# A change to a kernel

A Trainium2 kernel in raw Bass. Each change is traced through the code before it is run; then its result is given, and at the end why.

## The inputs

From the reference program:

~~~python
kernel_name = 'mk_flamingo_gated_d1_seqx_r8_c8f56e'
~~~

The reference program's inputs, by name, type and shape:

~~~text
x: float32 [4, 512, 128]
ctx_1024: float32 [4, 77, 128]
g_xattn: float32 [1]
g_ffn: float32 [1]
L0_xattn_Wq: float32 [128, 128]
L0_xattn_bq: float32 [128]
L0_xattn_Wk: float32 [128, 128]
L0_xattn_bk: float32 [128]
L0_xattn_Wv: float32 [128, 128]
L0_xattn_bv: float32 [128]
L0_xattn_Wo: float32 [128, 128]
L0_xattn_bo: float32 [128]
L0_ffn_Wqkv: float32 [6, 128, 3072]
L0_ffn_q_scale: float32 [6, 64]
L0_ffn_k_scale: float32 [6, 64]
L0_ffn_Wo: float32 [6, 1024, 128]
L0_ffn_ln_g: float32 [6, 128]
L0_ffn_ln_b: float32 [6, 128]
L0_ffn_W1: float32 [6, 128, 682]
L0_ffn_b1: float32 [6, 682]
L0_ffn_W2: float32 [6, 341, 128]
L0_ffn_b2: float32 [6, 128]
~~~

## The kernel

This version passes the check below. Parts that the changes do not touch are left out, as marked.

~~~python
from contextlib import ExitStack
import numpy as np
import concourse.bass as bass
from concourse import mybir
F32 = mybir.dt.float32
BF16 = mybir.dt.bfloat16
ALU = mybir.AluOpType
ACT = mybir.ActivationFunctionType
AX = mybir.AxisListType
P = 128
B, N, C = 4, 512, 128
CTX = 77
DEPTH, HEADS, DH, WIN = 6, 16, 64, 32
INNER = HEADS * DH
DFF = 341
TPG = N // P
GROUPS = DEPTH * B
HALVES = 2
UPG = TPG * HALVES
UNITS = GROUPS * UPG
HU = HEADS // HALVES
HP = HU // 2
UW = HU * DH
# ... lines 24 to 33 left out
def constants():
    f = np.float32
    half = np.arange(0, DH, 2, dtype=f)
    inv_freq = (f(1.0) / f(10000.0) ** (half / f(DH))).astype(f)
    t = np.arange(N, dtype=f)
    freqs = t[:, None] * inv_freq[None, :]
    base = (half + f(0.4 * DH)) / f(1.4 * DH)
# ... lines 41 to 49 left out
    rope = tables.reshape(TPG, P, 4 * DH).transpose(1, 0, 2)
# ... lines 51 to 57 left out
def build(nc, x_in, ctx_in, g_xattn, g_ffn, Wq, bq, Wk, bk, Wv, bv, Wo_x, bo, Wqkv, q_scale, k_scale,
          Wo, ln_g, ln_b, W1, b1, W2, b2, rope_in, mats_in, mask_in, out):
    ctx = ExitStack()
    with ctx:
        def sb(name, shape, dt=F32):
            return ctx.enter_context(nc.sbuf_tensor(name, shape, dt))
        def sem(name):
            return ctx.enter_context(nc.semaphore(name))
        QK = [ctx.enter_context(nc.psum_tensor(f"qk_bank{i}", [P, 2 * UW], F32)) for i in range(2)]
        SC_BANK = ctx.enter_context(nc.psum_tensor("sc_bank", [P, UW], F32))
        RING = [ctx.enter_context(nc.psum_tensor(f"ring_bank{i}", [P, UW], F32)) for i in range(RINGS)]
        ps = [QK[0][:, 0:UW], QK[0][:, UW:], QK[1][:, 0:UW], QK[1][:, UW:],
# ... lines 70 to 73 left out
        rope = sb("rope", [P, TPG, 4 * DH])
        scales = sb("scales", [P, 2, 4 * DH])
        tables = sb("tables", [P, 2, TPG, 4 * DH])
        wqkv = sb("wqkv", [P, 2, 3 * INNER])
        wo = sb("wo", [P, 2, KO, C])
        w1 = sb("w1", [P, DFF + len(BLK) * P])
        w2 = sb("w2", [P, len(BLK), C])
        cols = sb("cols", [P, DEPTH, 9])
        b1f = sb("b1f", [P, 2, 6])
        x1 = sb("x1", [P, B * TPG, C])
        xT = sb("xT", [P, B, N + 1])
        dT = sb("dT", [P, N])
        dsq = sb("dsq", [P, N])
        xnT = sb("xnT", [P, N])
        uT = sb("uT", [P, len(BLK), N])
        rstd = sb("rstd", [P, N])
        minus_half = sb("minus_half", [P, TPG])
        sq = sb("sq", [P, 2 * UW])
        qkn = sb("qkn", [P, 2, 2 * UW])
        turned = sb("turned", [P, 2, 4, UW])
        ss = sb("ss", [P, 2 * HU])
        ssm = sb("ssm", [P, 2, 2 * HU])
        lnn = sb("lnn", [P, 2, 2 * HU])
        seed = sb("seed", [P, 2, 2 * HU])
        step = sb("step", [P, 2 * HU])
        rn = sb("rn", [P, 2, 2 * HU])
        shift_back = sb("shift_back", [P, 1])
        norm_min = sb("norm_min", [P, 2 * HU])
        qT = sb("qT", [P, 2, HP, P])
        kB = sb("kB", [P, HALVES * HP, 2, WIN + N])
        vs = sb("vs", [P, VS, 2, HP, DH])
        vw = sb("vw", [P, 2, NW, 2, HP * DH])
        pr = sb("pr", [P, 2, UW])
        pT = sb("pT", [P, 2, HP, P])
        o = sb("o", [P, 2, UW])
        oT = sb("oT", [P, KO, N])
        mx = sb("mx", [P, 2, HU])
        rs = sb("rs", [P, 2, HU])
        rr = sb("rr", [P, 2, HU])
        free = vw[:, :, :, :, :].rearrange("p k w h n -> p (k w h n)")
        def take(start, groups, width):
            return free[:, start:start + groups * width].rearrange("p (a c) -> p a c", c=width)
        wx_in, wxT = take(0, 4, C), take(512, 4, C)
# ... lines 117 to 124 stand in the diff
        flat = lambda ap: ap.rearrange("p k q -> p (k q)")
        lane0 = [oT[:, b, :] for b in range(B)]
        lane1 = [oT[:, B + b, :] for b in range(B)]
        lane2 = [uT[:, 0, :], uT[:, 1, :], uT[:, 2, :], dT[:, :]]
        xn_x = [quad(lane0[b]) for b in range(B)]
        x_nat = xn_x
        xnT_x = lane1
        pr_x = [quad(lane1[b][:, 0:TPG * CTX], CTX) for b in range(B)]
        res_x = [quad(lane1[b]) for b in range(B)]
        q_x = pT_x = rT_x = lane2
        small = lambda b, start, n: xnT[:, 64 * b + start:64 * b + start + n]
# ... lines 136 to 141 stand in the diff
        mats_dma = sem("mats_dma")
        cst_dma = sem("cst_dma")
        scale_dma = sem("scale_dma")
        small_dma = sem("small_dma")
        wx_dma = sem("wx_dma")
        w_dma = sem("w_dma")
        w1_dma = sem("w1_dma")
        w2_dma = sem("w2_dma")
        cols_dma = sem("cols_dma")
        out_dma = sem("out_dma")
# ... lines 152 to 157 stand in the diff
        table_ready = sem("table_ready")
        wxT_mm = sem("wxT_mm")
        wxT_ev = sem("wxT_ev")
        ctxT_mm = sem("ctxT_mm")
        ctxT_ev = sem("ctxT_ev")
        kx_mm = sem("kx_mm")
        kx_ev = sem("kx_ev")
        vx_mm = sem("vx_mm")
        vx_ev = sem("vx_ev")
        a_stat = sem("a_stat")
        a_rstd = sem("a_rstd")
        a_xn = sem("a_xn")
        a_xnT = sem("a_xnT")
        a_xnTev = sem("a_xnTev")
        a_q = sem("a_q")
        a_qev = sem("a_qev")
        a_sc = sem("a_sc")
        a_mx = sem("a_mx")
        a_sub = sem("a_sub")
        a_exp = sem("a_exp")
        a_sum = sem("a_sum")
        a_rec = sem("a_rec")
        a_pn = sem("a_pn")
        a_pT = sem("a_pT")
        a_pTev = sem("a_pTev")
        a_att = sem("a_att")
        a_res = sem("a_res")
# ... lines 185 to 190 stand in the diff
        b_x = sem("b_x")
        b_xT = sem("b_xT")
        xT_ready = sem("xT_ready")
        ring_made = [sem(f"ring_made{i}") for i in range(RINGS)]
        ring_read = [sem(f"ring_read{i}") for i in range(RINGS)]
        qk_mm = sem("qk_mm")
        sq_done = sem("sq_done")
        ss_done = sem("ss_done")
        ssm_done = sem("ssm_done")
        ln_done = sem("ln_done")
        seed_done = sem("seed_done")
        newton_done = sem("newton_done")
        rn_done = sem("rn_done")
        qn_done = sem("qn_done")
        kn_done = sem("kn_done")
        q_turned = sem("q_turned")
        k_turned = sem("k_turned")
        q_summed = sem("q_summed")
        k_summed = sem("k_summed")
        sc_open = sem("sc_open")
        mask_done = sem("mask_done")
        score_mm = sem("score_mm")
        max_done = sem("max_done")
        sub_done = sem("sub_done")
        exp_done = sem("exp_done")
        sum_done = sem("sum_done")
        rec_done = sem("rec_done")
        dsq_done = sem("dsq_done")
        f_ln = sem("f_ln")
        f_seeded = sem("f_seeded")
        f_half = sem("f_half")
# ... lines 222 to 225 left out
        def heads(ap, d=DH):
            return ap.rearrange("p (h d) -> p h d", d=d)
        def spread(ap, n):
            return ap.unsqueeze(2).to_broadcast([P, ap.shape[1], n])
        def place(u):
            g, s = u // UPG, u % UPG
            return g, g // B, g % B, s // HALVES, s % HALVES
        def vw_count(u):
            return 16 * sum(2 * NW + (2 if v % UPG >= HALVES else 0) for v in range(u % 2, u + 1, 2))
        turns = {}
        def made(name, i):
            turn = turns[name, i]
            return ring_made[turn % RINGS], turn // RINGS + 1
        def evicted(name, i):
            turn = turns[name, i]
            return ring_read[turn % RINGS], turn // RINGS + 1
        block = ctx.enter_context(nc.Block())
        @block.tensor
        def _(pe):
            pe.wait_ge(mats_dma, 16 * 2)
            pe.wait_ge(wx_dma, 16 * 5)
            for i in range(4):
                mm = pe.transpose(ps[6][:, i * C:(i + 1) * C], wx_in[:, i, :], ident[:, :])
            mm.then_inc(wxT_mm, 1)
            for b in range(B):
                mm = pe.transpose(ps[7][:, b * CTX:(b + 1) * CTX], ctx_sb[:, b, :], ident[0:CTX, 0:CTX])
            mm.then_inc(ctxT_mm, 1)
            pe.wait_ge(wxT_ev, 1)
            for b in range(B):
                pe.wait_ge(a_xn, 4 * b + 4)
                for t in range(TPG):
                    mm = pe.transpose(first_bank[b][:, t * P:(t + 1) * P], xn_x[b][:, t, :], ident[:, :])
# ... lines 258 to 264 stand in the diff
            for b in range(B):
                pe.wait_ge(a_xnTev, b + 1)
                pe.matmul(second_bank[b][:, :], wxT[:, 0, :], xnT_x[b], start=True, stop=True).then_inc(a_q, 1)
            for b in range(B):
                pe.wait_ge(a_qev, b + 1)
                for t in range(TPG):
# ... lines 271 to 281 stand in the diff
                if b == B - 1:
                    pe.wait_ge(vx_ev, 1)
                for t in range(TPG):
                    mm = pe.transpose(second_bank[b][0:CTX, t * P:(t + 1) * P], pr_x[b][:, t, :], ident[:, :])
                mm.then_inc(a_pT, 1)
            for b in range(B):
                pe.wait_ge(a_pTev, b + 1)
                for t in range(TPG):
                    mm = pe.matmul(first_bank[b][:, t * P:(t + 1) * P], pT_x[b][0:CTX, t * P:(t + 1) * P], vx[:, b, :],
                                   start=True, stop=True)
                mm.then_inc(a_att, 1)
            for b in range(B):
                pe.wait_ge(a_res, b + 1)
# ... lines 295 to 313 stand in the diff
                return turns[name, i]
            def queries_keys(u):
                if not 0 <= u < UNITS:
                    return
                g, layer, b, t, half = place(u)
                if u % UPG == 0 and layer == 0:
                    pe.wait_ge(xT_ready, 2 * (b + 1))
                if u == 1:
                    pe.wait_ge(xT_ready, 4)
                if u % UPG == 0 and layer > 0:
                    pe.wait_ge(*evicted("down", g - B))
                if u % (UPG * B) == 0:
                    pe.wait_ge(w_dma, 16 * 2 * (1 + B * layer))
                pe.wait_ge(qn_done, past(u - 1))
                tok = xT[:, b, t * P:(t + 1) * P]
                for i in range(2):
                    cut = i * INNER + half * UW
                    mm = pe.matmul(QK[u % 2][:, i * UW:(i + 1) * UW], tok, wqkv[:, layer % 2, cut:cut + UW],
                                   start=True, stop=True)
                mm.then_inc(qk_mm, 1)
            def values(u):
                if not 0 <= u < UNITS:
                    return
                g, layer, b, t, half = place(u)
                i = turn("v", u)
                if u == 0:
                    pe.wait_ge(xT_ready, 2 * B)
                cut = 2 * INNER + half * UW
                pe.wait_ge(ring_read[i % RINGS], i // RINGS)
                pe.matmul(RING[i % RINGS][:, :], xT[:, b, t * P:(t + 1) * P], wqkv[:, layer % 2, cut:cut + UW],
# ... lines 344 to 364 left out
            def scores(u):
                if not 0 <= u < UNITS:
                    return
                g, layer, b, t, half = place(u)
                pe.wait_ge(mask_done, u + 1)
                pe.wait_ge(*evicted("q", u))
                for k in range(HP):
                    for w in range(NW):
                        c0 = P * t + WIN * w
                        mm = pe.matmul(heads(SC_BANK[WIN * w:WIN * (w + 1), k * P:(k + 1) * P]),
                                       qT[:, u % 2, k, WIN * w:WIN * (w + 1)],
                                       kB[:, HP * half + k, :, c0:c0 + 2 * WIN], start=False, stop=True,
                                       tile_position=(0, WIN * w), skip_group_check=True)
# ... lines 378 to 387 left out
            def attend(u):
# ... lines 389 to 394 left out
                for k in range(HP):
                    for w in range(NW):
                        mm = pe.matmul(heads(RING[i % RINGS][WIN * w:WIN * (w + 1), k * P:(k + 1) * P]),
# ... lines 398 to 421 left out
            def fold_bias(g):
# ... lines 423 to 431 left out
                for j in range(2):
                    for k in range(3):
                        mm = pe.matmul(RING[i % RINGS][:, 3 * j + k:3 * j + k + 1], w1[:, DFF * j + k * P:DFF * j + (k + 1) * P],
                                       cols[:, layer, 1:2], start=True, stop=True)
# ... lines 436 to 471 left out
            def transpose_out(g):
# ... lines 473 to 477 left out
                for t in range(TPG):
# ... lines 479 to 486 left out
                scores(n - 3)
                transpose_p(n - 4)
                if s == 0:
                    mean(g - 2)
                if s == 2:
                    fold_bias(g - 2)
                if s == 3:
                    up("gate", 1, g - 2, 0)
                    up("gate", 1, g - 2, 2)
                transpose_k(n - 2)
                if s == 1:
                    variance(g - 2)
                if s == 2:
                    project_out(g - 1, 0)
                if s == 3:
                    up("gate", 1, g - 2, 1)
                    up("a", 0, g - 2, 0)
                if s == 4:
                    up("a", 0, g - 2, 2)
                if s == 5:
                    up("a", 0, g - 2, 1)
                if s == 6:
                    project_out(g - 1, 1)
                if s == 7:
                    down(g - 2)
                if s == 0:
                    transpose_out(g - 3)
                transpose_q(n - 2)
        @block.scalar
        def _(act):
            act.wait_ge(wxT_mm, 1)
# ... lines 518 to 524 stand in the diff
                act.activation(xnT_x[b], first_bank[b][:, :], ACT.Copy).then_inc(a_xnTev, 1)
                if b == 0:
                    act.wait_ge(small_dma, 16 * 6)
# ... lines 528 to 539 stand in the diff
            for b in range(B):
                act.wait_ge(a_pT, b + 1)
                act.activation(pT_x[b][0:CTX, :], second_bank[b][0:CTX, :], ACT.Copy).then_inc(a_pTev, 1)
            for b in range(B):
                act.wait_ge(a_rT, b + 1)
                act.activation(rT_x[b], second_bank[b][:, :], ACT.Copy).then_inc(a_rTev, 1)
            for b in range(B):
                act.wait_ge(b_xT, b + 1)
                act.activation(xT[0:64, b, 0:N], second_bank[b][0:64, :], ACT.Copy).then_inc(xT_ready, 1)
                act.activation(xT[64:C, b, 1:N + 1], second_bank[b][64:C, :], ACT.Copy).then_inc(xT_ready, 1)
            act.preload_act_table_set("natural_log_exp_and_others")
            act.wait_ge(zero_ready, 2)
            def squares(u):
                if not 0 <= u < UNITS:
                    return
                act.wait_ge(ss_done, u)
                act.wait_ge(qk_mm, u + 1)
                act.activation(sq[:, :], QK[u % 2][:, :], ACT.Square).then_inc(sq_done, 1)
            def copy_v(u):
                if not 0 <= u < UNITS:
                    return
                i = turns["v", u]
                if u >= VS - 2:
                    act.wait_ge(vw_dma[u % 2], vw_count(u - VS + 2))
                act.wait_ge(ring_made[i % RINGS], i // RINGS + 1)
                act.activation(vs[:, u % VS], RING[i % RINGS][:, :].rearrange("p (k h d) -> p h k d", h=2, d=DH),
                               ACT.Copy).then_inc(ring_read[i % RINGS], 1)
            def norm_seed(u):
                if not 0 <= u < UNITS:
                    return
                act.wait_ge(ssm_done, u + 1)
                act.activation(lnn[:, u % 2, :], ssm[:, u % 2, :], ACT.Ln, scale=LN_SHIFT).then_inc(ln_done, 1)
                act.wait_ge(ln_done, u + 1)
                act.activation(seed[:, u % 2, :], lnn[:, u % 2, :], ACT.Exp, bias=shift_back[:, 0:1],
                               scale=-0.5).then_inc(seed_done, 1)
            def copy_qT(u):
                if not 0 <= u < UNITS:
                    return
                i = turns["q", u]
                act.wait_ge(score_mm, past(u - 1))
                act.wait_ge(ring_made[i % RINGS], i // RINGS + 1)
                act.activation(flat(qT[:, u % 2]), RING[i % RINGS][:, :], ACT.Copy).then_inc(ring_read[i % RINGS], 1)
            def copy_kB(u):
                if not 0 <= u < UNITS:
                    return
                g, layer, b, t, half = place(u)
                i = turns["k", u]
                act.wait_ge(ring_made[i % RINGS], i // RINGS + 1)
                for h in range(2):
                    ev = act.activation(kB[64 * h:64 * h + 64, HP * half:HP * half + HP, h, WIN + P * t:WIN + P * t + P],
                                        RING[i % RINGS][64 * h:64 * h + 64, :].rearrange("p (k q) -> p k q", q=P), ACT.Copy)
                ev.then_inc(ring_read[i % RINGS], 1)
            def fill_mask(u):
# ... lines 593 to 597 left out
                act.activation(heads(SC_BANK[:, :]), mask_f[:, min(u % UPG // HALVES, 1), :].unsqueeze(1).to_broadcast(
                    [P, HU, 2 * WIN]), ACT.Copy).then_inc(mask_done, 1)
# ... lines 600 to 604 left out
            def copy_pT(u):
# ... lines 606 to 611 left out
                act.activation(flat(pT[:, u % 2]), RING[i % RINGS][:, :], ACT.Copy).then_inc(ring_read[i % RINGS], 1)
            def copy_oT(u):
                if not 0 <= u < UNITS:
                    return
                g, layer, b, t, half = place(u)
# ... lines 617 to 620 left out
                act.activation(oT[:, HP * half:HP * half + HP, t * P:(t + 1) * P],
                               RING[i % RINGS][:, :].rearrange("p (k q) -> p k q", q=P),
                               ACT.Copy).then_inc(ring_read[i % RINGS], 1)
# ... lines 624 to 628 left out
            def rstd_seed(g):
# ... lines 630 to 632 left out
                act.activation(rstd[:, :], dsq[:, :], ACT.Ln).then_inc(f_ln, 1)
                act.wait_ge(f_ln, g + 1)
                act.activation(rstd[:, :], rstd[:, :], ACT.Exp, scale=-0.5).then_inc(f_seeded, 1)
                act.wait_ge(f_seeded, g + 1)
                act.activation(xnT[:, :], rstd[:, :], ACT.Square, scale=0.5 ** 0.5).then_inc(f_half, 1)
# ... lines 638 to 643 left out
            def gelu(g, k):
                if not 0 <= g < GROUPS:
                    return
                i, m = turns[f"gate{k}", g], BLK[k][1]
                act.wait_ge(*evicted("fold", g - g % B))
                act.wait_ge(ring_made[i % RINGS], i // RINGS + 1)
                act.activation(uT[0:m, k, :], RING[i % RINGS][0:m, :], ACT.Gelu,
                               bias=b1f[0:m, g // B % 2, 3 + k:4 + k]).then_inc(ring_read[i % RINGS], 1)
            for n in range(SLOTS):
                g, s = n // UPG, n % UPG
                copy_qT(n - 3)
                norm_seed(n - 1)
                if s == 1:
                    square_d(g - 2)
                if s == 3:
                    gelu_table(g - 2)
                copy_v(n)
                copy_oT(n - 6)
                squares(n)
                copy_pT(n - 4)
                if s == 3:
                    gelu(g - 2, 0)
                    gelu(g - 2, 2)
                copy_kB(n - 2)
                if s == 2:
                    rstd_seed(g - 2)
                if s == 3:
                    gelu(g - 2, 1)
                fill_mask(n - 2)
                if s == 3:
                    exp_table(g - 2)
# ... lines 675 to 686 stand in the diff
                dve.wait_ge(stat, 2 * TPG * b + TPG)
                for t in range(TPG):
                    dve.bn_aggr(mv_x[b][:, t, :], stats_x[b][:, t, :]).then_inc(stat, 1)
            def normalise(b, src, dst, stat, rst, done):
                dve.wait_ge(rst, 2 * b + 2)
                dve.wait_ge(stat, 2 * TPG * b + 2 * TPG)
                for t in range(TPG):
                    dve.tensor_scalar(dst[b][:, t, :], src(b, t), mv_x[b][:, t, 0:1], rstd_x[b][:, t:t + 1],
                                      ALU.subtract, ALU.mult).then_inc(done, 1)
            row = lambda b, t: x1[:, TPG * b + t, :]
            for b in range(B + 1):
                if b < B:
                    dve.wait_ge(x_dma[b // 2], 16)
# ... lines 700 to 711 stand in the diff
                dve.wait_ge(a_sum, b + 1)
                dve.reciprocal(rr_x[b], rs_x[b]).then_inc(a_rec, 1)
                dve.wait_ge(a_rec, b + 1)
                dve.tensor_tensor(pr_x[b], pr_x[b], spread(rr_x[b], CTX), ALU.mult).then_inc(a_pn, 1)
            for b in range(B):
# ... lines 717 to 727 stand in the diff
                    statistics(b, row, b_stat)
                if b > 0:
                    normalise(b - 1, row, x_nat, b_stat, b_rstd, b_x)
            def sum_squares(u):
                if not 0 <= u < UNITS:
                    return
                dve.wait_ge(sq_done, u + 1)
                dve.tensor_reduce(ss[:, :], heads(sq[:, :]), AX.X, ALU.add).then_inc(ss_done, 1)
            def clamp_squares(u):
                if not 0 <= u < UNITS:
                    return
                dve.wait_ge(ss_done, u + 1)
                dve.tensor_tensor(ssm[:, u % 2, :], ss[:, :], norm_min[:, :], ALU.max).then_inc(ssm_done, 1)
            def newton(u):
                if not 0 <= u < UNITS:
                    return
                sd, r = seed[:, u % 2, :], rn[:, u % 2, :]
                dve.wait_ge(seed_done, u + 1)
                dve.scalar_tensor_tensor(out=step[:, :], in0=sd, scalar=-0.5, in1=sd,
                                         op0=ALU.mult, op1=ALU.mult).then_inc(newton_done, 1)
                dve.wait_ge(newton_done, 2 * u + 1)
                dve.tensor_tensor(step[:, :], step[:, :], ssm[:, u % 2, :], ALU.mult).then_inc(newton_done, 1)
                dve.wait_ge(newton_done, 2 * u + 2)
                dve.scalar_tensor_tensor(out=r, in0=step[:, :], scalar=1.5, in1=sd,
                                         op0=ALU.add, op1=ALU.mult).then_inc(rn_done, 1)
            def scale_k(u):
                if not 0 <= u < UNITS:
                    return
                dve.wait_ge(k_turned, past(2 * (u - 1)))
                dve.wait_ge(rn_done, u + 1)
                dve.tensor_tensor(heads(qkn[:, u % 2, UW:]), heads(QK[u % 2][:, UW:]), spread(rn[:, u % 2, HU:], DH),
                                  ALU.mult).then_inc(kn_done, 1)
            def scale_q(u):
# ... lines 761 to 764 left out
                dve.tensor_tensor(heads(qkn[:, u % 2, 0:UW]), heads(QK[u % 2][:, 0:UW]), spread(rn[:, u % 2, 0:HU], DH),
                                  ALU.mult).then_inc(qn_done, 1)
            def maxima(u):
# ... lines 768 to 770 left out
                dve.tensor_reduce(mx[:, u % 2, :], heads(SC_BANK[:, :]), AX.X, ALU.max).then_inc(max_done, 1)
            def less_maxima(u):
# ... lines 773 to 777 left out
                dve.tensor_tensor(heads(pr[:, u % 2, :]), heads(SC_BANK[:, :]), spread(mx[:, u % 2, :], DH),
                                  ALU.subtract).then_inc(sub_done, 1)
            def sum_p(u):
# ... lines 781 to 783 left out
                dve.tensor_reduce(rs[:, u % 2, :], heads(pr[:, u % 2, :]), AX.X, ALU.add).then_inc(sum_done, 1)
# ... lines 785 to 791 left out
            def scale_o(u):
# ... lines 793 to 799 left out
                dve.tensor_tensor(heads(o[:, u % 2, :]), heads(RING[i % RINGS][:, :]), spread(rr[:, u % 2, :], DH),
                                  ALU.mult).then_inc(ring_read[i % RINGS], 1)
            def add_attention(g, h):
# ... lines 803 to 805 left out
                low, high = xT[0:64, g % B, HALF * h:HALF * (h + 1)], xT[64:C, g % B, HALF * h + 1:HALF * (h + 1) + 1]
                dve.wait_ge(ring_made[i % RINGS], i // RINGS + 1)
                dve.tensor_tensor(low, low, RING[i % RINGS][0:64, 0:HALF], ALU.add)
                dve.tensor_tensor(high, high, RING[i % RINGS][64:C, 0:HALF], ALU.add).then_inc(ring_read[i % RINGS], 1)
            def add_bias(g):
# ... lines 811 to 814 left out
                dve.tensor_tensor(b1f[:, layer % 2, :], RING[i % RINGS][:, 0:6], cols[:, layer, 2:8],
                                  ALU.add).then_inc(ring_read[i % RINGS], 1)
# ... lines 817 to 823 left out
            def add_eps(g):
# ... lines 825 to 828 left out
                dve.tensor_scalar(dsq[:, :], RING[i % RINGS][:, :], LN_EPS, None,
                                  ALU.add).then_inc(ring_read[i % RINGS], 1)
            def rstd_newton(g):
# ... lines 832 to 834 left out
                dve.tensor_tensor(dsq[:, :], dsq[:, :], xnT[:, :], ALU.mult).then_inc(f_newton, 1)
                dve.wait_ge(f_newton, g + 1)
                dve.scalar_tensor_tensor(out=rstd[:, :], in0=dsq[:, :], scalar=1.5, in1=rstd[:, :],
                                         op0=ALU.subtract, op1=ALU.mult).then_inc(rstd_done, 1)
            def layer_norm(g):
# ... lines 840 to 842 left out
                dve.scalar_tensor_tensor(out=xnT[:, :], in0=dT[:, :], scalar=cols[:, g // B, 0:1], in1=rstd[:, :],
                                         op0=ALU.mult, op1=ALU.mult).then_inc(xn_done, 1)
            def gated(g, k):
# ... lines 846 to 850 left out
                dve.scalar_tensor_tensor(out=uT[0:m, k, :], in0=RING[i % RINGS][0:m, :],
                                         scalar=b1f[0:m, g // B % 2, k:k + 1], in1=uT[0:m, k, :],
                                         op0=ALU.add, op1=ALU.mult).then_inc(ring_read[i % RINGS], 1)
            def add_ffn(g):
# ... lines 855 to 857 left out
                low, high = xT[0:64, g % B, 0:N], xT[64:C, g % B, 1:N + 1]
                to = (xnT[0:64, :], xnT[64:C, :]) if layer == DEPTH - 1 else (low, high)
                dve.wait_ge(ring_made[i % RINGS], i // RINGS + 1)
                dve.scalar_tensor_tensor(out=to[0], in0=RING[i % RINGS][0:64, :], scalar=cols[0:64, layer, 8:9], in1=low,
                                         op0=ALU.add, op1=ALU.add)
                dve.scalar_tensor_tensor(out=to[1], in0=RING[i % RINGS][64:C, :], scalar=cols[64:C, layer, 8:9], in1=high,
                                         op0=ALU.add, op1=ALU.add).then_inc(ring_read[i % RINGS], 1)
            def finish(g):
# ... lines 866 to 868 left out
                rows = x1[:, TPG * b:TPG * (b + 1), :].rearrange("p t c -> p (t c)")
                dve.wait_ge(ring_made[i % RINGS], i // RINGS + 1)
                dve.scalar_tensor_tensor(out=rows, in0=RING[i % RINGS][:, :], scalar=tg[:, 1:2], in1=rows,
                                         op0=ALU.mult, op1=ALU.add).then_inc(ring_read[i % RINGS], 1)
            for n in range(SLOTS):
# ... lines 874 to 876 left out
                scale_k(n - 2)
                scale_q(n - 2)
                maxima(n - 4)
                invert_sum(n - 5)
                less_maxima(n - 4)
                if s == 1:
                    centre(g - 2)
                if s == 2:
                    add_eps(g - 2)
                if s == 3:
                    add_bias(g - 2)
                if s == 5:
                    gated(g - 2, 2)
                if s == 6:
                    gated(g - 2, 1)
                sum_squares(n - 1)
                if s == 0:
                    add_ffn(g - 3)
                clamp_squares(n - 1)
                if s == 3:
                    add_attention(g - 1, 0)
                    rstd_newton(g - 2)
                if s == 7:
                    add_attention(g - 1, 1)
                if s == 4:
                    gated(g - 2, 0)
                scale_o(n - 5)
                if s == 3:
                    layer_norm(g - 2)
                if s == 1:
# ... lines 907 to 915 stand in the diff
                    pool.tensor_scalar(vare_x[b], mv_x[b][:, :, 1], LN_EPS, None, ALU.add).then_inc(rst, 1)
# ... lines 917 to 928 stand in the diff
            def turn_by_cos(u, i):
                g, layer, b, t, half = place(u)
                table = tables[:, layer % 2, t, 2 * DH * i:2 * DH * i + DH]
                return pool.tensor_tensor(heads(turned[:, u % 2, 2 * i, :]), heads(qkn[:, u % 2, i * UW:(i + 1) * UW]),
                                          table.unsqueeze(1).to_broadcast([P, HU, DH]), ALU.mult)
            def turn_by_sin(u, i):
                g, layer, b, t, half = place(u)
                table = tables[:, layer % 2, t, 2 * DH * i + DH:2 * DH * (i + 1)]
                return pool.tensor_tensor(
                    halves(turned[:, u % 2, 2 * i + 1, :]), halves(qkn[:, u % 2, i * UW:(i + 1) * UW])[:, :, ::-1, :],
                    table.rearrange("p (a d) -> p a d", a=2).unsqueeze(1).to_broadcast([P, HU, 2, DH // 2]), ALU.mult)
            def turn_q(u):
                if not 0 <= u < UNITS:
                    return
                if u >= 2:
                    pool.wait_ge(*evicted("q", u - 2))
                pool.wait_ge(qn_done, u + 1)
                turn_by_cos(u, 0).then_inc(q_turned, 1)
                turn_by_sin(u, 0).then_inc(q_turned, 1)
            def turn_k(u):
                if not 0 <= u < UNITS:
                    return
                if u >= 2:
                    pool.wait_ge(*evicted("k", u - 2))
                if u % (UPG * B) == 0:
                    pool.wait_ge(table_ready, TPG * (u // (UPG * B) + 1))
                pool.wait_ge(kn_done, u + 1)
                turn_by_cos(u, 1).then_inc(k_turned, 1)
                turn_by_sin(u, 1).then_inc(k_turned, 1)
            def sum_q(u):
                if not 0 <= u < UNITS:
                    return
                pool.wait_ge(q_turned, 2 * u + 2)
                q = turned[:, u % 2, 0, :]
                pool.tensor_tensor(q, q, turned[:, u % 2, 1, :], ALU.add).then_inc(q_summed, 1)
            def sum_k(u):
                if not 0 <= u < UNITS:
                    return
                pool.wait_ge(k_turned, 2 * u + 2)
                k = turned[:, u % 2, 2, :]
                pool.tensor_tensor(k, k, turned[:, u % 2, 3, :], ALU.add).then_inc(k_summed, 1)
            def next_table(g):
                if not 0 <= g < GROUPS - B:
                    return
                layer, part = g // B + 1, g % B
                if part == 0:
                    pool.wait_ge(scale_dma, 16 * 6 * (g // B + 2))
                pool.tensor_tensor(tables[:, (g // B + 1) % 2, part, :], rope[:, part, :], scales[:, layer % 2, :],
                                   ALU.mult).then_inc(table_ready, 1)
            for n in range(SLOTS):
                g, s = n // UPG, n % UPG
                turn_k(n)
                sum_k(n)
                turn_q(n)
                sum_q(n)
                if s == 4:
                    next_table(g)
        @block.sync
        def _(sp):
# ... lines 988 to 993 stand in the diff
            for i, w in enumerate((Wq, Wk, Wv, Wo_x)):
# ... lines 995 to 1005 stand in the diff
                for i, s in enumerate((q_scale, k_scale)):
                    for dst, src in ((0, 0), (DH, h), (DH + h, 0)):
                        n = DH if dst == 0 else h
                        sp.dma_start(scales[:, layer % 2, 2 * DH * i + dst:2 * DH * i + dst + n],
                                     s[layer:layer + 1, src:src + n].to_broadcast([P, n])).then_inc(scale_dma, 16)
            layer_scales(0)
            sp.dma_start(wqkv[:, 0, :], Wqkv[0]).then_inc(w_dma, 16)
            sp.dma_start(wo[:, 0, :, :], Wo[0].rearrange("(k p) n -> p k n", p=P)).then_inc(w_dma, 16)
            sp.dma_start(w1[:, 0:2 * DFF], W1[0]).then_inc(w1_dma, 16)
            def second_weights(layer):
# ... lines 1016 to 1022 stand in the diff
                sp.dma_start(cols[:, :, 8], b2.rearrange("l p -> p l")).then_inc(cols_dma, 16)
                for half in range(2):
                    for i, (r, m) in enumerate(BLK):
                        sp.dma_start(cols[0:m, :, 2 + 3 * half + i],
                                     b1[:, DFF * half + r:DFF * half + r + m].rearrange("l p -> p l")
                                     ).then_inc(cols_dma, 16)
            def v_copies(u):
                if not 0 <= u < UNITS:
                    return
                k, s = u % 2, u % UPG
                src = vs[:, u % VS]
                rows = lambda ap: ap.rearrange("p a d -> p (a d)")
                if u == 0:
                    sp.wait_ge(vw_zero, 1)
                sp.wait_ge(*evicted("v", u))
                if u >= 2:
                    sp.wait_ge(*made("pv", u - 2))
                for h in range(2):
                    for w in range(NW):
                        if w > 0:
                            sp.dma_start(vw[64 * h:64 * h + 64, k, w, h, :],
                                         rows(src[WIN * (w - 1):WIN * (w + 1), h])).then_inc(vw_dma[k], 16)
                            continue
                        sp.dma_start(vw[64 * h + WIN:64 * h + 64, k, w, h, :],
                                     rows(src[0:WIN, h])).then_inc(vw_dma[k], 16)
                        if s >= HALVES:
                            sp.dma_start(vw[64 * h:64 * h + WIN, k, w, h, :],
                                         rows(vs[P - WIN:P, (u - 2) % VS, h])).then_inc(vw_dma[k], 16)
            def next_projections(g):
                if not 0 <= g < GROUPS - B:
# ... lines 1053 to 1072 left out
            for n in range(SLOTS):
                g, s = n // UPG, n % UPG
                if s == 0 and g % B == 0 and g < GROUPS - B:
                    sp.wait_ge(table_ready, TPG * (g // B + 1))
# ... lines 1077 to 1085 left out
            for b in range(B):
                sp.wait_ge(*evicted("out", GROUPS - B + b))
                sp.dma_start(ot[:, TPG * b:TPG * (b + 1), :], x1[:, TPG * b:TPG * (b + 1), :]).then_inc(out_dma, 16)
# ... lines 1089 to 1092 left out
def kernel(**inputs):
# ... lines 1094 to 1104 left out
    out = nc.dram_tensor("out_0_dram", (B, N, C), _mybir.dt.float32, kind="ExternalOutput").ap()
# ... lines 1106 to 1108 left out
~~~

## The check

Each version is built for the chip and then run in the instruction-level simulator with its race detector on. The run must end, and the outputs must be finite and agree with the reference within bounds. A version can fail by a data race, a semaphore race, a deadlock, NaN or inf, wrong values, a read of memory that it has not written, or a refusal by the build. The simulator fills memory that was never written with NaN and refuses most reads of bytes that still belong to an earlier tile. The race detector takes semaphore waits and drains, with what follows from them, as order. Queue order serves between TensorE's matmuls and transposes, except in the row-tile case below; on another engine it does not order a compute instruction's write after an earlier compute instruction's read, whatever the distance. It also counts as data races, when nothing orders them, two engines on one PSUM bank and 32-partition quadrant, reads included; two matmuls from different row tiles of one tiling mode into one bank and quadrant; and two Pool instructions in which different Q7 cores both read or both write the same 16 partitions, the cores being counted from each operand's start partition. A wait on an engine's compute instruction covers its earlier compute instructions. Most reads of SBUF or PSUM bytes last written under another tensor's name are refused, padding included.

## Change 1, to the kernel above

~~~diff
--- before.py
+++ after.py
@@ -117,8 +117,6 @@
         ctx_sb, vx = take(1024, B, C)[0:CTX], take(1536, B, C)[0:CTX]
         ctxT, kxT = take(2048, B, CTX), take(2560, B, CTX)
         bcol = sb("bcol", [P, 2])
-        brow = sb("brow", [1, 2, C])
-        ones = sb("ones", [1, P])
         gcol = sb("gcol", [P, 2])
         tg = sb("tg", [P, 2])
         quad = lambda ap, n=C: ap.rearrange("p (t c) -> p t c", c=n)
@@ -136,6 +134,8 @@
         stats_x = [quad(small(b, 0, 6 * TPG), 6) for b in range(B)]
         mv_x = [quad(small(b, 24, 2 * TPG), 2) for b in range(B)]
         vare_x, rstd_x, mx_x, rs_x, rr_x = ([small(b, 32 + 4 * i, TPG) for b in range(B)] for i in range(5))
+        bias_x = rstd[:, 0:2 * C].rearrange("p (i c) -> p i c", c=C)
+        bo_t = rstd[:, 2 * C:3 * C]
         first_bank = [ps[2 * b] for b in range(B)]
         second_bank = [ps[2 * b + 1] for b in range(B)]
         x_dma = [sem(f"x_dma{i}") for i in range(2)]
@@ -152,6 +152,7 @@
         vw_dma = [sem(f"vw_dma{i}") for i in range(2)]
         cst_ready = sem("cst_ready")
         zero_ready = sem("zero_ready")
+        cols_zero = sem("cols_zero")
         w1_pad = sem("w1_pad")
         vw_zero = sem("vw_zero")
         tanh_ready = sem("tanh_ready")
@@ -185,6 +186,8 @@
         a_rT = sem("a_rT")
         a_rTev = sem("a_rTev")
         a_y = sem("a_y")
+        bo_ready = sem("bo_ready")
+        bo_added = sem("bo_added")
         a_x1 = sem("a_x1")
         b_stat = sem("b_stat")
         b_rstd = sem("b_rstd")
@@ -258,7 +261,6 @@
                 mm.then_inc(a_xnT, 1)
                 if b == 0:
                     pe.wait_ge(ctxT_ev, 1)
-                    pe.wait_ge(cst_ready, 4)
                     pe.matmul(ps[7][:, 0:B * CTX], wxT[:, 1, :], ctxT[:, :, :].rearrange("p b s -> p (b s)"),
                               start=True, stop=True).then_inc(kx_mm, 1)
             pe.wait_ge(kx_ev, 1)
@@ -271,11 +273,8 @@
                     mm = pe.matmul(first_bank[b][:, t * P:t * P + CTX], q_x[b][:, t * P:(t + 1) * P], kxT[:, b, :],
                                    start=True, stop=True)
                 mm.then_inc(a_sc, 1)
-            pe.wait_ge(small_dma, 16 * 6)
-            for b in range(B):
-                o_ = ps[7][0:CTX, b * C:(b + 1) * C]
-                pe.matmul(o_, ones[0:1, 0:CTX], brow[0:1, 0, :], start=True, stop=False)
-                mm = pe.matmul(o_, ctxT[:, b, :], wxT[:, 2, :], start=False, stop=True)
+            for b in range(B):
+                mm = pe.matmul(ps[7][0:CTX, b * C:(b + 1) * C], ctxT[:, b, :], wxT[:, 2, :], start=True, stop=True)
             mm.then_inc(vx_mm, 1)
             for b in range(B):
                 pe.wait_ge(a_pn, b + 1)
@@ -295,19 +294,18 @@
                 for t in range(TPG):
                     mm = pe.transpose(second_bank[b][:, t * P:(t + 1) * P], res_x[b][:, t, :], ident[:, :])
                 mm.then_inc(a_rT, 1)
-                pe.matmul(heads(first_bank[b][:, :], C), ones[0:1, :],
-                          brow[0:1, 1, :].unsqueeze(1).to_broadcast([1, TPG, C]), start=True, stop=True)
             for b in range(B):
                 pe.wait_ge(a_rTev, b + 1)
                 for t in range(TPG):
                     mm = pe.matmul(first_bank[b][:, t * P:(t + 1) * P], rT_x[b][:, t * P:(t + 1) * P], wxT[:, 3, :],
-                                   start=False, stop=True, skip_group_check=True)
+                                   start=True, stop=True)
                 mm.then_inc(a_y, 1)
             for b in range(B):
                 pe.wait_ge(b_x, 4 * b + 4)
                 for t in range(TPG):
                     mm = pe.transpose(second_bank[b][:, t * P:(t + 1) * P], x_nat[b][:, t, :], ident[:, :])
                 mm.then_inc(b_xT, 1)
+            pe.wait_ge(cst_ready, 3)
             pe.matmul(SC_BANK[:, :], mean_w[:, :], rT_x[1], start=True, stop=True).then_inc(sc_open, 1)
             def turn(name, i):
                 turns[name, i] = len(turns)
@@ -518,7 +516,7 @@
             act.activation(wxT[:, :, :].rearrange("p a c -> p (a c)"), ps[6][:, :], ACT.Copy).then_inc(wxT_ev, 1)
             act.wait_ge(ctxT_mm, 1)
             act.activation(ctxT[:, :, :].rearrange("p b s -> p (b s)"), ps[7][:, 0:B * CTX], ACT.Copy).then_inc(ctxT_ev, 1)
-            act.wait_ge(cst_ready, 4)
+            act.wait_ge(cst_ready, 3)
             act.wait_ge(mats_dma, 16 * 2)
             for b in range(B):
                 act.wait_ge(a_xnT, b + 1)
@@ -528,12 +526,10 @@
                     act.wait_ge(kx_mm, 1)
                     act.activation(kxT[:, :, :].rearrange("p b s -> p (b s)"), ps[7][:, 0:B * CTX], ACT.Identity,
                                    bias=bcol[:, 1:2]).then_inc(kx_ev, 1)
+                    act.activation(tg[:, :], gcol[:, :], ACT.Tanh).then_inc(tanh_ready, 1)
             for b in range(B):
                 act.wait_ge(a_q, b + 1)
                 act.activation(q_x[b], second_bank[b][:, :], ACT.Identity, bias=bcol[:, 0:1]).then_inc(a_qev, 1)
-            act.activation(tg[:, :], gcol[:, :], ACT.Tanh).then_inc(tanh_ready, 1)
-            act.wait_ge(vx_mm, 1)
-            act.activation(vx[:, :, :].rearrange("p b c -> p (b c)"), ps[7][0:CTX, :], ACT.Copy).then_inc(vx_ev, 1)
             for b in range(B):
                 act.wait_ge(a_sub, b + 1)
                 act.activation(pr_x[b], pr_x[b], ACT.Exp, scale=float(C) ** -0.5).then_inc(a_exp, 1)
@@ -675,12 +671,12 @@
                 exponentials(n - 3)
         @block.vector
         def _(dve):
-            dve.memset(ones[:, :], 1.0).then_inc(cst_ready, 1)
             dve.memset(minus_half[:, :], -0.5).then_inc(cst_ready, 1)
             dve.memset(shift_back[:, :], 0.5 * float(np.log(LN_SHIFT))).then_inc(cst_ready, 1)
             dve.memset(norm_min[:, :], NORM_MIN ** 2)
             dve.memset(mean_w[:, :], 1.0 / C).then_inc(cst_ready, 1)
             dve.memset(xT[64:C, :, 0:1], 0.0)
+            dve.memset(kB[:, 0:2, :, :], 0.0).then_inc(zero_ready, 1)
             def statistics(b, src, stat):
                 for t in range(TPG):
                     dve.bn_stats(stats_x[b][:, t, :], src(b, t)).then_inc(stat, 1)
@@ -700,12 +696,18 @@
                     statistics(b, row, a_stat)
                 if b > 0:
                     normalise(b - 1, row, xn_x, a_stat, a_rstd, a_xn)
+            dve.wait_ge(small_dma, 16 * 6)
+            dve.wait_ge(tanh_ready, 1)
+            dve.tensor_scalar(bo_t, bias_x[:, 1, :], tg[:, 0:1], None, ALU.mult).then_inc(bo_ready, 1)
             for b in range(B):
                 dve.wait_ge(a_sc, b + 1)
                 sc = heads(first_bank[b][:, :], P)[:, :, 0:CTX]
                 dve.tensor_reduce(mx_x[b], sc, AX.X, ALU.max).then_inc(a_mx, 1)
                 dve.wait_ge(a_mx, b + 1)
                 dve.tensor_tensor(pr_x[b], sc, spread(mx_x[b], CTX), ALU.subtract).then_inc(a_sub, 1)
+            dve.wait_ge(vx_mm, 1)
+            dve.tensor_tensor(vx[:, :, :], heads(ps[7][0:CTX, :], C),
+                              bias_x[0:CTX, 0, :].unsqueeze(1).to_broadcast([CTX, B, C]), ALU.add).then_inc(vx_ev, 1)
             for b in range(B):
                 dve.wait_ge(a_exp, b + 1)
                 dve.tensor_reduce(rs_x[b], pr_x[b], AX.X, ALU.add).then_inc(a_sum, 1)
@@ -717,11 +719,11 @@
                 dve.wait_ge(a_att, b + 1)
                 dve.wait_ge(a_xn, 4 * b + 4)
                 dve.tensor_tensor(res_x[b], heads(first_bank[b][:, :], P), xn_x[b], ALU.add).then_inc(a_res, 1)
-            dve.wait_ge(tanh_ready, 1)
             for b in range(B + 1):
                 if b < B:
                     rows = x1[:, TPG * b:TPG * (b + 1), :]
                     dve.wait_ge(a_y, b + 1)
+                    dve.wait_ge(bo_added, b + 1)
                     dve.scalar_tensor_tensor(out=rows, in0=heads(first_bank[b][:, :], P), scalar=tg[:, 0:1],
                                              in1=rows, op0=ALU.mult, op1=ALU.add).then_inc(a_x1, 1)
                     dve.wait_ge(a_x1, b + 1)
@@ -907,9 +909,10 @@
                     finish(g - 3)
         @block.gpsimd
         def _(pool):
-            pool.memset(cols[:, :, :], 0.0).then_inc(zero_ready, 1)
+            pool.memset(cols[:, :, :], 0.0).then_inc(cols_zero, 1)
             pool.memset(w1[:, 2 * DFF:], 0.0).then_inc(w1_pad, 1)
-            pool.wait_ge(cst_ready, 3)
+            pool.memset(kB[:, 2:, :, :], 0.0).then_inc(zero_ready, 1)
+            pool.wait_ge(cst_ready, 1)
             def inverse_roots(stat, rst):
                 for b in range(B):
                     pool.wait_ge(stat, 2 * TPG * b + 2 * TPG)
@@ -917,12 +920,16 @@
                     pool.wait_ge(rst, 2 * b + 1)
                     pool.tensor_tensor(rstd_x[b], vare_x[b], minus_half[:, 0:TPG], ALU.pow).then_inc(rst, 1)
             inverse_roots(a_stat, a_rstd)
-            pool.memset(kB[:, :, :, :], 0.0).then_inc(zero_ready, 1)
-            inverse_roots(b_stat, b_rstd)
             pool.wait_ge(cst_dma, 16)
             pool.wait_ge(scale_dma, 16 * 6)
             for t in range(TPG):
                 pool.tensor_tensor(tables[:, 0, t, :], rope[:, t, :], scales[:, 0, :], ALU.mult).then_inc(table_ready, 1)
+            pool.wait_ge(bo_ready, 1)
+            for b in range(B):
+                rows = x1[:, TPG * b:TPG * (b + 1), :]
+                pool.wait_ge(a_xn, 4 * b + 4)
+                pool.tensor_tensor(rows, rows, bo_t.unsqueeze(1).to_broadcast([P, TPG, C]), ALU.add).then_inc(bo_added, 1)
+            inverse_roots(b_stat, b_rstd)
             pool.wait_ge(b_xT, B)
             pool.memset(free, 0.0).then_inc(vw_zero, 1)
             halves = lambda ap: ap.rearrange("p (h a d) -> p h a d", a=2, d=DH // 2)
@@ -988,6 +995,7 @@
             xt = x_in.rearrange("b (t p) c -> p (b t) c", p=P)
             half = B * TPG // 2
             sp.dma_start(x1[:, 0:half, :], xt[:, 0:half, :]).then_inc(x_dma[0], 16)
+            sp.dma_start(x1[:, half:, :], xt[:, half:, :]).then_inc(x_dma[1], 16)
             sp.dma_start(ident[:, :], mats_in).then_inc(mats_dma, 16)
             sp.dma_start(mask_f[:, :, :], mask_in).then_inc(mats_dma, 16)
             sp.dma_start(ctx_sb[:, :, :], ctx_in.rearrange("b s c -> s b c")).then_inc(wx_dma, 16)
@@ -995,11 +1003,10 @@
                 sp.dma_start(wx_in[:, i, :], w).then_inc(wx_dma, 16)
             sp.dma_start(bcol[:, 0:1], bq.unsqueeze(1)).then_inc(small_dma, 16)
             sp.dma_start(bcol[:, 1:2], bk.unsqueeze(1)).then_inc(small_dma, 16)
-            sp.dma_start(brow[:, 0, :], bv.unsqueeze(0)).then_inc(small_dma, 16)
-            sp.dma_start(brow[:, 1, :], bo.unsqueeze(0)).then_inc(small_dma, 16)
+            sp.dma_start(bias_x[:, 0, :], bv.unsqueeze(0).to_broadcast([P, C])).then_inc(small_dma, 16)
+            sp.dma_start(bias_x[:, 1, :], bo.unsqueeze(0).to_broadcast([P, C])).then_inc(small_dma, 16)
             sp.dma_start(gcol[:, 0:1], g_xattn.unsqueeze(0).to_broadcast([P, 1])).then_inc(small_dma, 16)
             sp.dma_start(gcol[:, 1:2], g_ffn.unsqueeze(0).to_broadcast([P, 1])).then_inc(small_dma, 16)
-            sp.dma_start(x1[:, half:, :], xt[:, half:, :]).then_inc(x_dma[1], 16)
             sp.dma_start(rope[:, :, :], rope_in).then_inc(cst_dma, 16)
             def layer_scales(layer):
                 h = DH // 2
@@ -1016,7 +1023,7 @@
                 sp.dma_start(w2[:, 0:2, :], W2[layer, 0:2 * P, :].rearrange("(i p) n -> p i n", p=P)).then_inc(w2_dma, 16)
                 sp.dma_start(w2[0:DFF - 2 * P, 2, :], W2[layer, 2 * P:DFF, :]).then_inc(w2_dma, 16)
             second_weights(0)
-            sp.wait_ge(zero_ready, 1)
+            sp.wait_ge(cols_zero, 1)
             with nc.allow_non_contiguous_dma(reason="a few bias columns"):
                 sp.dma_start(cols[:, :, 0], ln_g.rearrange("l p -> p l")).then_inc(cols_dma, 16)
                 sp.dma_start(cols[:, :, 1], ln_b.rearrange("l p -> p l")).then_inc(cols_dma, 16)
~~~

### Trace

1. Hunks in order.
 - `brow` and `ones` are deleted.
 - `bias_x = rstd[:, 0:2*C]` (columns 0-255) and `bo_t = rstd[:, 2*C:3*C]` (256-383) become views of `rstd`, which is [128, 512].
 - Semaphores `cols_zero`, `bo_ready` and `bo_added` are added.
 - PE: `wait_ge(cst_ready, 4)` before the kx matmul and `wait_ge(small_dma, 96)` go. The bv and bo bias matmuls go. The v and y matmuls take `start=True`. A `cst_ready` 3 wait is placed before the `mean_w` matmul.
 - ACT: the `cst_ready` wait becomes 3, Tanh moves into b == 0, and the vx evacuation with its `vx_mm` wait goes.
 - DVE: the `ones` memset goes and a memset of `kB[:, 0:2]` comes. `bo_t` and the vx add are new. The `tanh_ready` wait moves up and a `bo_added` wait is added.
 - Pool: `cols` signals `cols_zero`, and `kB[:, 2:]` is cleared early. The tables and the x1 bias add come before `inverse_roots(b_stat, ...)`.
 - SP: the second x1 half is issued earlier, bv and bo are broadcast to 128 partitions, and SP waits on `cols_zero`.

2. `cst_ready` counts. The increments are now minus_half (1), shift_back (2) and mean_w (3), all on DVE. ScalarE and VectorE queues are strict FIFO by the Trainium skill's PSUM page, so count 1 can only be minus_half. Pool's `wait_ge(cst_ready, 1)` therefore guards exactly its `minus_half` read in the pow. ACT and PE wait for 3, the total. No printed line still waits for 4. `norm_min` is written before the `mean_w` memset, so ACT's wait at 3 covers it. DVE's later waits on ACT results carry that back.

3. `zero_ready`. There is one increment from DVE (kB blocks 0-1) and one from Pool (kB blocks 2-7). ACT's `wait_ge(zero_ready, 2)` needs both, so the arrival order does not matter. Could a waiter for 1 be met by either? The only printed one was SP's, now `cols_zero` 1, raised by the `cols` memset alone. The kB shape is [128, 8, 2, 544], and 0:2 with 2: covers all eight blocks without overlap. `copy_kB` writes come after ACT's wait. No early view (lanes in oT, uT, dT; small in xnT; take in vw; `bias_x` and `bo_t` in `rstd`) lies in kB.

4. Removed PE waits. The kx matmul reads `wxT` and `ctxT`, guarded by `wxT_ev` and `ctxT_ev`. The v matmul reads the same tensors, and nothing from the small DMAs. `mean_w` is first read after the new wait for 3. These waits are sufficient.

5. v matmuls in ps[7]. ps[7] is `second_bank[3]`; its last content was q for b=3, read by ACT, and PE has passed `wait_ge(a_qev, 4)`. Four `start=True` matmuls write columns 0-127, 128-255, 256-383 and 384-511 on 77 partitions. Each start clears has_written bits but not data, per the Trainium skill's PSUM page, and none of them accumulates, so all four results remain. The y matmuls in `first_bank[b]` are likewise single full-column products. PE has passed `a_res` b+1, hence DVE has read the attention result.

6. vx on DVE. `wait_ge(vx_mm, 1)` precedes the read of ps[7]. Operands are [77, 4, 128] from PSUM, [77, 1→4, 128] from `rstd` and [77, 4, 128] out to vw space: one PSUM input, all fp32, all starting at partition 0. `bias_x` is covered by DVE's `small_dma` 96, and six DMAs raise it (bq, bk, bv, bo, two gates). Does PE overwrite ps[7] during the read? Its b=3 pT transposes follow `pe.wait_ge(vx_ev, 1)`, which also precedes the first PE read of `vx`. ACT's later read of ps[7] waits for `a_pT` 4, behind that same wait.

7. Cycle around vx and tanh. DVE finishes every `normalise`, then waits for `tanh_ready`. ACT's tanh needs `kx_mm`, which needs `a_xn` 4, the weights and `ctxT_ev`: all earlier. DVE waits for `vx_mm` after issuing all four subtractions. PE reaches v after `a_qev` 4, which ACT supplies from `a_q` with no wait on DVE beyond `a_xn` and the early `cst_ready` 3. PE's `a_pn` waits come after v. There is no loop. The gate read by tanh follows ACT's own `small_dma` 96 wait.

8. `bo_t` and x1. DVE computes bo*tg0 after `tanh_ready`, and Pool waits for `bo_ready` 1. For b=0 Pool waits for `a_xn` 4, for b=2 it waits for 12, for b=3 it waits for 16. Four increments per b come from `normalise`, the last reader of those x1 rows, and completion also covers the earlier `bn_stats`. Different b touch disjoint rows. DVE's in-place update waits for `bo_added` b+1. The result is y*tg + (x + bo*tg), equal to the former (y + bo)*tg + x. `res_x` takes `xn_x` from lane0, not x1, so the added bias does not leak into the residual.

9. Pool order. `inverse_roots(a)` needs only stats and its own memsets. `cst_dma` and 96 on `scale_dma` are issued by SP before its first printed wait, `cols_zero`, which Pool raised first. `bo_ready` follows the a-side chain. `inverse_roots(b)` needs `b_stat`, which needs `bo_added`, already issued by then. All Pool operands are SBUF from partition 0, so each core keeps its own 16 partitions. This closes as live.

10. `rstd` reuse. Its next writer is ACT's Ln in `rstd_seed(g - 2)`, first at g=2. The last early readers are the vx add (→ `vx_ev` → PE) and Pool's add (→ `bo_added` → DVE x1 → `b_x` → PE → `b_xT` → ACT). ACT waits for `b_xT` 4 before the main loop, so both readers are ordered. The bytes stay under the name `rstd`, and columns 384-511 are not read early.

11. SP side. The x1 halves keep separate semaphores, and DVE waits for `x_dma[b // 2]` 16. The bv and bo broadcasts are [128, 128] into distinct columns; a DMA source may repeat. Pool's final `memset(free)` waits for `b_xT` 4, behind PE's reads of vx and, through `vx_ev`, DVE's write. SBUF use falls.

12. Unseen lines, such as the definitions at 70-73 and several waits, could hold a stale `cst_ready` 4 or another `zero_ready` 1; nothing printed suggests one. The riskiest new access is Pool's in-place add on x1, closed by `pool.wait_ge(a_xn, 4 * b + 4)` and `dve.wait_ge(bo_added, b + 1)`. The next riskiest is DVE's read of ps[7], closed by `vx_mm` and `vx_ev`. No fault has been found, and the forecast is that this version passes.

Verdict before the run: it passes the check (chance of passing: 90 in 100).

### Result

The version passed the check. It also gave the right result on a Trainium2 chip.

## Why change 1 passed

A near version failed with a semaphore race:

~~~text
SemaphoreRace: SP (I-28767) waits for semaphore $115 zero_ready >= 1, which can be met by Pool (I-26353) (incremented it to 1) and also by DVE (I-19707) (incremented it to 3): on hardware the wait may pass after either.
~~~

From that version to this one:

~~~diff
--- before.py
+++ after.py
@@ -153,4 +153,5 @@
         cst_ready = sem("cst_ready")
         zero_ready = sem("zero_ready")
+        cols_zero = sem("cols_zero")
         w1_pad = sem("w1_pad")
         vw_zero = sem("vw_zero")
@@ -544,5 +545,5 @@
                 act.activation(xT[64:C, b, 1:N + 1], second_bank[b][64:C, :], ACT.Copy).then_inc(xT_ready, 1)
             act.preload_act_table_set("natural_log_exp_and_others")
-            act.wait_ge(zero_ready, 3)
+            act.wait_ge(zero_ready, 2)
             def squares(u):
                 if not 0 <= u < UNITS:
@@ -909,5 +910,5 @@
         @block.gpsimd
         def _(pool):
-            pool.memset(cols[:, :, :], 0.0).then_inc(zero_ready, 1)
+            pool.memset(cols[:, :, :], 0.0).then_inc(cols_zero, 1)
             pool.memset(w1[:, 2 * DFF:], 0.0).then_inc(w1_pad, 1)
             pool.memset(kB[:, 2:, :, :], 0.0).then_inc(zero_ready, 1)
@@ -1023,5 +1024,5 @@
                 sp.dma_start(w2[0:DFF - 2 * P, 2, :], W2[layer, 2 * P:DFF, :]).then_inc(w2_dma, 16)
             second_weights(0)
-            sp.wait_ge(zero_ready, 1)
+            sp.wait_ge(cols_zero, 1)
             with nc.allow_non_contiguous_dma(reason="a few bias columns"):
                 sp.dma_start(cols[:, :, 0], ln_g.rearrange("l p -> p l")).then_inc(cols_dma, 16)
~~~

The place most easily broken is the split of the `kB` clear. DVE now raises `zero_ready` after `kB[:, 0:2]`, and Pool raises it after `kB[:, 2:]`. SP, however, needs one particular memset: `cols` must be zero before the DMAs fill `cols[:, :, 0]` and the other columns.

The near version kept `cols` on `zero_ready` as well, with `sp.wait_ge(zero_ready, 1)`. The message says that Pool's increment (to 1) or DVE's (to 3 in that run) can meet this wait. Nothing orders the two engines, so a first increment from DVE could release SP while Pool is still clearing `cols`, and zeros could land over loaded biases (that order was not run). The rule comes from the message: a wait that the increment of either of two unordered engines can meet, without the other's, is a race, even when the simulated order is harmless.

Here `pool.memset(cols[:, :, :], 0.0).then_inc(cols_zero, 1)` is the only printed increment of `cols_zero`, and SP waits on it. `zero_ready` is left with two increments, and `act.wait_ge(zero_ready, 2)` needs both, so their order cannot matter.

The other new accesses are ordered too: `vx_mm` and `vx_ev` bracket DVE's read of `ps[7]`, while `a_xn`, `bo_ready` and `bo_added` bracket Pool's add on `x1`.

The trace in hindsight. The forecast was right. Step 3 decided it: it asked whether a waiter for 1 could be met by either engine, and closed that with `cols_zero` and the full count of 2. Recounted, `cst_ready` has 3 increments, `small_dma` reaches 96, and `kB` has 8 blocks split 2 and 6. One sentence of step 9 is false, without effect on the verdict: `inverse_roots(a_stat, a_rstd)` also needs `minus_half`, which DVE writes and Pool awaits with `pool.wait_ge(cst_ready, 1)`, as step 2 says. DVE's memset comes before all its waits, so no loop arises. Step 12 named Pool's add on `x1` as the riskiest access, while the near version broke at the semaphore of step 3; steps 8 and 3 close both. Step 12 left open a stale `cst_ready` 4 or another `zero_ready` 1 in left-out lines; the pass settles for the checker that neither does harm.

To carry over. When a memset is split over two engines that raise one semaphore, list every wait on that semaphore: a wait for less than the full count that needs one engine's increment but can be met by the other's without it must get a semaphore of its own or wait for the full count, unless the other engine's increment is ordered after that wait or after the increments it counts.
